# A change to a kernel

A Trainium2 kernel in raw Bass. Each change is traced through the code before it is run; then its result is given, and at the end why.

## The inputs

The reference program's inputs, by name, type and shape:

~~~text
L0_attn_x: float32 [16, 256, 128]
L0_attn_A_log: float32 [128, 16]
L0_attn_D_param: float32 [128]
L0_attn_W_bc: float32 [128, 32]
L0_attn_W_dt: float32 [128, 64]
L0_attn_W_dtproj: float32 [64, 128]
L0_attn_b_dtproj: float32 [128]
L0_ffn_gate_w: float32 [8, 128]
L0_ffn_w1: float32 [8, 128, 512]
L0_ffn_b1: float32 [8, 512]
L0_ffn_w2: float32 [8, 512, 128]
L0_ffn_b2: float32 [8, 128]
L1_attn_W_Q: float32 [128, 128]
L1_attn_W_K: float32 [128, 128]
L1_attn_W_V: float32 [128, 128]
L1_ffn_gamma: float32 [128]
L1_ffn_beta: float32 [128]
L1_ffn_Wg: float32 [8, 128]
L1_ffn_bg: float32 [8]
L1_ffn_W1: float32 [8, 512, 128]
L1_ffn_b1: float32 [8, 512]
L1_ffn_W2: float32 [8, 128, 512]
L1_ffn_b2: float32 [8, 128]
~~~

## The kernel

This version passes the check below. Parts that the changes do not touch are left out, as marked.

~~~python
from contextlib import ExitStack, contextmanager
import concourse.bass as bass
from concourse import mybir
ALU = mybir.AluOpType
ACT = mybir.ActivationFunctionType
AX_X = mybir.AxisListType.X
F32, F16, BF16 = mybir.dt.float32, mybir.dt.float16, mybir.dt.bfloat16
I32, U32 = mybir.dt.int32, mybir.dt.uint32
P = 128
SEQ, SLEN, D = 16, 256, 128
NTOK = SEQ * SLEN
TILES = NTOK // P
GROUPS = 8
TG = TILES // GROUPS
GC = TG * P
NS = 16
RANK = 64
NE = 8
HID = 512
HC = HID // P
HEADS, HD = 16, 8
LN_EPS = 1e-5
TOP_EPS = (1e-9, 1e-8)
BLOCKS = 72
FIRST = 2
BPG = BLOCKS // (GROUPS - FIRST)
ROWF = 2 * D + 2
XR = 4
assert BLOCKS >= 2 * TILES + NE - 1 and BPG % XR == 0
class Steps:
    def __init__(self, eng, sem):
        self.eng, self.sem, self.n, self.off = eng, sem, 0, 0
    def done(self, ins):
        ins.then_inc(self.sem, 1)
        self.n += 1
    def wait(self):
        self.eng.wait_ge(self.sem, self.off + self.n)
    def seq(self, ins):
        self.done(ins)
        self.wait()
    @contextmanager
    def loop(self, first, end, per):
        n0 = self.n
        with self.eng.Fori(first, end) as i:
            self.off = (i - first) * per
            yield i
        assert self.n == n0 + per, (self.n - n0, per)
        self.n, self.off = n0 + per * (end - first), 0
def hold_of(eng, held):
    return lambda: eng.sem_inc(held, 1)
def build(nc, a, out):
    ctx = ExitStack()
    with ctx:
        def sb(name, shape, dt=F32):
            return ctx.enter_context(nc.sbuf_tensor(name, shape, dt))
        def ps(name, shape, dt=F32):
            return ctx.enter_context(nc.psum_tensor(name, shape, dt))
        def sem(name):
            return ctx.enter_context(nc.semaphore(name))
        def dram(name, shape, dt):
            return nc.dram_tensor(name, shape, dt, kind="Internal").ap()
        slots_dram = [dram(f"slots{l}", [BLOCKS * P, ROWF], F16) for l in range(2)]
        NRES = 2 * NTOK
        res_dram = [dram(f"results{l}", [NRES, D], F32) for l in range(2)]
# ... lines 65 to 68 left out
        rows = sb("rows", [P, TILES, ROWF], F16)
        decay = sb("decay", [P, NS, GC])
        work = sb("work", [P, 8, GC])
        w1h = sb("w1h", [P, 2 * NE * HID], F16)
        w1l = sb("w1l", [P, 2 * NE * HID], F16)
        w2h = sb("w2h", [P, 2 * NE * HID], F16)
        w2l = sb("w2l", [P, 2 * NE * HID], F16)
        xrow = sb("xrow", [P, XR, ROWF], F16)
        xrT = sb("xrT", [P, 2, 2 * D], F16)
        hid = sb("hid", [P, 2, HID])
        hid_h = sb("hid_h", [P, 2, HID], F16)
        hid_l = sb("hid_l", [P, 2, HID], F16)
        res = sb("res", [P, XR, D])
        b1 = sb("b1", [P, 2 * NE * HC])
        idf = sb("idf", [P, P])
# ... lines 84 to 87 left out
        wbc = sb("wbc", [P, 96])
        wdt = sb("wdt", [P, RANK])
        wdp = sb("wdp", [RANK, D])
        gate = sb("gate", [P, 2, NE])
        cols = sb("cols", [P, 2 + NS])
# ... lines 93 to 105 left out
        eid = sb("eid", [1, BLOCKS], I32)
        pb = ps("pb", [P, 4, GC])
        py = ps("py", [P, GC])
        px = ps("px", [P, 2 * D], F16)
        ph = ps("ph", [P, HID])
        po = ps("po", [P, GC])
        s_x = sem("s_x")
        s_small = sem("s_small")
# ... lines 114 to 117 left out
        s_disp = [sem(f"s_disp{l}") for l in range(2)]
        s_row = [sem(f"s_row{i}") for i in range(XR)]
        s_sent = [sem(f"s_sent{i}") for i in range(XR)]
        s_back = [sem(f"s_back{i}") for i in range(2)]
        s_out = sem("s_out")
        s_pool = sem("s_pool")
        s_act = sem("s_act")
        s_dve = sem("s_dve")
# ... lines 126 to 134 left out
        s_xT = sem("s_xT")
        s_lg, s_lgout = sem("s_lg"), sem("s_lgout")
        s_bc, s_parts = sem("s_bc"), sem("s_parts")
        s_low, s_lowout = sem("s_low"), sem("s_lowout")
        s_pre = sem("s_pre")
        s_soft = sem("s_soft")
        s_delta = sem("s_delta")
        s_mask, s_rank = sem("s_mask"), sem("s_rank")
        s_expin, s_expout = sem("s_expin"), sem("s_expout")
# ... lines 144 to 151 left out
        s_yT, s_yTT = sem("s_yT"), sem("s_yTT")
        s_att = sem("s_att")
        s_xr, s_xrout = sem("s_xr"), sem("s_xrout")
        s_l1, s_gelu, s_hl = sem("s_l1"), sem("s_gelu"), sem("s_hl")
        s_l2, s_res = sem("s_l2"), sem("s_res")
        s_x1 = sem("s_x1")
        s_add = sem("s_add")
        s_xf, s_gb = sem("s_xf"), sem("s_gb")
        s_xg = sem("s_xg")
        s_qkv, s_v = sem("s_qkv"), sem("s_v")
        s_qks, s_qke = sem("s_qks"), sem("s_qke")
        s_p1, s_tsum = sem("s_p1"), sem("s_tsum")
        block = ctx.enter_context(nc.Block())
# ... lines 165 to 169 left out
        parts_f = parts[:, :].bitcast(F32)
        wqkv = parts_f[:, 0:3 * D]
        gb = parts_f[:, 3 * D:5 * D].rearrange("p (k d) -> p k d", k=2)
        fill = xrow[:, 0, :]
        tmp_a = hid_h[:, :, :].rearrange("p r c -> p (r c)").bitcast(F32)
        tmp_b = hid_l[:, :, :].rearrange("p r c -> p (r c)").bitcast(F32)
        yT = work[:, 7, :]
        xTg = work[:, 6, :]
        fill_id = fill[:, :].bitcast(I32)[:, D:D + 1]
        work_all = work[:, :, :].rearrange("p a c -> p (a c)")
        xn = work_all.rearrange("p (t c) -> p t c", c=D)
        x_all = x[:, :, :].rearrange("p t c -> p (t c)")
        xf = big[:, :].rearrange("p (t c) -> p t c", t=TILES)
        logits_all = logits[:, :, :].rearrange("p t k -> p (t k)")
        low = res[:, :, :].rearrange("p r c -> p (r c)")[0:RANK, :]
        product = decay_all.rearrange("p (k t c) -> p k t c", k=2, t=TG)
        SMALL = 13
        def ids_of(r):
            return xrow[:, r, :].bitcast(I32)[:, D:D + 1]
        def group(g):
            return bass.ds(g * GC, GC)
        def tile(g, t):
            return bass.ds(g * GC + t * P, P)
        def col(i):
            return bass.ds(i, 1)
        def blockno(l, g, j):
            return (g - FIRST) * BPG + (j + l * BLOCKS)
        def turn(l, g, j):
            return (g - FIRST) * (BPG // XR) + (j // XR + l * (BLOCKS // XR))
        def expert(e, g, j):
            return e.value_load(eid[0:1, col((g - FIRST) * BPG + j)], min_val=0, max_val=NE - 1)
        @block.sync
        def _(e):
            e.dma_start(x[:, :, :], a["x"].rearrange("(t p) d -> p t d", p=P)).then_inc(s_x, 16)
            small = [(wbc[:, 32 * q:32 * q + 32], a["W_bc"]) for q in range(3)]
            small += [(wdt[:, :], a["W_dt"]), (wdp[:, :], a["W_dtproj"]), (gate[:, 0, :], a["gate_0"]),
                      (gate[:, 1, :], a["gate_1"]), (cols[:, 0:1], a["b_dt"]),
                      (cols[:, 1:2], a["D_param"]), (cols[:, 2:2 + NS], a["A_log"]),
                      (b1[:, 0:NE * HC], a["b1_0"]), (b1[:, NE * HC:2 * NE * HC], a["b1_1"]),
                      (bgate[:, :], a["bg"].to_broadcast([P, NE]))]
            assert len(small) == SMALL
            for dst, src in small:
                e.dma_start(dst, src).then_inc(s_small, 16)
            for i in range(2 * NE):
                l, n = i // NE, i % NE
                if i >= 8:
                    e.wait_ge(s_wlo, i - 7)
                e.dma_start(stage[:, i % 8, 0:HID], a[f"w1_{l}"][n]).then_inc(s_stage[i % 8], 16)
                e.dma_start(stage[:, i % 8, HID:2 * HID], a[f"w2_{l}"][n]).then_inc(s_stage[i % 8], 16)
            e.wait_ge(s_const, 1)
            for l in range(2):
                e.dma_start(slots_dram[l].rearrange("(b p) c -> p b c", p=P),
                            fill[:, :].unsqueeze(1).to_broadcast([P, BLOCKS, ROWF])).then_inc(s_zeroed[l], 16)
            for l in range(2):
                e.wait_ge(s_disp[l], 16 * 2 * TILES)
                e.dma_start(b2, a[f"b2_{l}"].to_broadcast([P, NE * D])).then_inc(s_b2, 16)
                with e.Fori(FIRST, GROUPS) as g:
                    for j in range(BPG):
                        e.wait_ge(s_sent[j % XR], turn(l, g, j) * 16)
                        e.dma_start(xrow[:, j % XR, :], slots_dram[l][bass.ds(blockno(0, g, j) * P, P), :])\
                            .then_inc(s_row[j % XR], 16)
                for r in range(XR):
                    e.wait_ge(s_sent[r], 16 * (l + 1) * (BLOCKS // XR))
                e.wait_ge(s_att, (l + 1) * GROUPS)
                if l == 0:
                    for dst, src in ((wqkv, a["wqkv"]), (gb[:, 0, :], a["gamma"].to_broadcast([P, D])),
                                     (gb[:, 1, :], a["beta"].to_broadcast([P, D]))):
                        e.dma_start(dst, src).then_inc(s_late, 16)
                with e.Fori(0, GROUPS // 2) as pair:
                    for par in range(2):
                        gg = pair * 2
                        e.wait_ge(s_x1, gg + (par + 1 + l * GROUPS))
                        for k in range(2):
                            e.dma_start(decay[:, 2 * par + k, :].rearrange("p (t c) -> p t c", t=TG),
                                        res_dram[l][bass.ds((gg + par) * GC + k * NTOK, GC), :].rearrange(
                                            "(t p) c -> p t c", p=P)).then_inc(s_back[par], 16)
        @block.gpsimd
        def _(e):
            st = Steps(e, s_pool)
            hold = hold_of(e, s_held[0])
            e.memset(ones[:, :], 1.0).then_inc(s_ones, 1)
            e.memset(idf[:, :], 0.0)
            e.memset(idh[:, :], 0.0)
            e.memset(upper[:, :], 1.0)
            e.memset(pick[:, :], 0.0)
            e.iota(count_i[:, :], pattern=[[1, BLOCKS]], base=0, channel_multiplier=0)
            st.seq(e.memset(fill[:, :], 0.0))
            e.affine_select(out=idf[:, :], in_=idf[:, :], compare_op=ALU.not_equal, fill=1.0, base=0,
                            pattern=[[-1, P]], channel_multiplier=1)
            e.affine_select(out=idh[:, :], in_=idh[:, :], compare_op=ALU.not_equal, fill=1.0, base=0,
                            pattern=[[-1, P]], channel_multiplier=1)
            e.affine_select(out=upper[:, :], in_=upper[:, :], compare_op=ALU.is_gt, fill=0.0, base=0,
                            pattern=[[1, P]], channel_multiplier=-1)
            e.iota(fill_id, pattern=[[0, 1]], base=NRES, channel_multiplier=0)
            for q in range(3):
                st.seq(e.affine_select(out=pick[:, :], in_=pick[:, :], compare_op=ALU.not_equal, fill=1.0,
                                       base=-32 * q, pattern=[[-1, 2 * NS]], channel_multiplier=1))
            e.memset(eid[:, :], 0).then_inc(s_const, 1)
            for i in range(2 * NE):
                e.wait_ge(s_whi, i + 1)
                sl = slice(i * HID, (i + 1) * HID)
                e.tensor_tensor(w1l[:, sl], stage[:, i % 8, 0:HID], w1h[:, sl], ALU.subtract)
                e.tensor_tensor(w2l[:, sl], stage[:, i % 8, HID:2 * HID], w2h[:, sl], ALU.subtract).then_inc(s_wlo, 1)
            for l in range(2):
                if l == 1:
                    with e.Fori(0, GROUPS) as g:
                        e.wait_ge(s_xn, g + (GROUPS + 1))
                        hold()
                        e.tensor_tensor(x_all[:, group(g)], x_all[:, group(g)], work_all[:, group(g)],
                                        ALU.add).then_inc(s_add, 1)
                    e.wait_ge(s_late, 48)
                    with st.loop(0, GROUPS, 1) as g:
                        gt = xf[:, bass.ds(g * TG, TG), :]
                        e.wait_ge(s_xf, g + 1)
                        hold()
                        st.seq(e.tensor_tensor(gt, gt, gb[:, 0:1, :].to_broadcast([P, TG, D]), ALU.mult))
                        hold()
                        e.tensor_tensor(gt, gt, gb[:, 1:2, :].to_broadcast([P, TG, D]), ALU.add).then_inc(s_gb, 1)
                st.seq(e.iota(rows_id, pattern=[[P, TILES]], base=0, channel_multiplier=1))
                e.wait_ge(s_zeroed[l], 16)
                e.wait_ge(s_slot, l + 1)
                for k in range(2):
                    for t in range(TILES):
                        e.indirect_dma_start(slots_dram[l], bass.IndirectOffsetOnAxis(slot[:, k, t:t + 1], 0),
                                             rows[:, t, :], None).then_inc(s_disp[l], 16)
                    if k == 0:
                        e.wait_ge(s_disp[l], 16 * TILES)
                        st.seq(e.iota(rows_id, pattern=[[P, TILES]], base=NTOK, channel_multiplier=1))
                with e.Fori(FIRST, GROUPS) as g:
                    for j in range(BPG):
                        e.wait_ge(s_res, blockno(l, g, j) + 1)
                        hold()
                        e.indirect_dma_start(res_dram[l], bass.IndirectOffsetOnAxis(ids_of(j % XR), 0),
                                             res[:, j % XR, :], None, bounds_check=NRES - 1,
                                             oob_is_err=False).then_inc(s_sent[j % XR], 16)
        @block.scalar
        def _(e):
            st = Steps(e, s_act)
            hold = hold_of(e, s_held[1])
            e.wait_ge(s_small, 16 * SMALL)
            e.activation(avec[:, :], cols[:, 2:2 + NS], ACT.Exp).then_inc(s_aexp, 1)
            def rstd_of(n):
                e.wait_ge(s_var, n)
                st.seq(e.activation(ntmp[:, :], vare[:, :], ACT.Ln))
                e.activation(rstd[:, :], ntmp[:, :], ACT.Exp, scale=-0.5).then_inc(s_rstd, 1)
            def gate_exp(n):
                e.wait_ge(s_expin, n)
                e.activation(logits_all, logits_all, ACT.Exp).then_inc(s_expout, 1)
            rstd_of(1)
            with st.loop(0, GROUPS, 2) as g:
                e.wait_ge(s_xnT, g + 1)
                hold()
                e.copy(xT[:, group(g)], py[:, :]).then_inc(s_xT, 1)
                e.wait_ge(s_low, g + 1)
                e.copy(low, pb[0:RANK, 3, :]).then_inc(s_lowout, 1)
                e.wait_ge(s_pre, g + 1)
                st.seq(e.activation(tmp_a[:, :], ph[:, :], ACT.Abs, bias=cols[:, 0:1]))
                st.seq(e.activation(tmp_a[:, :], tmp_a[:, :], ACT.Exp, scale=-1.0))
                e.wait_ge(s_delta, g)
                e.activation(tmp_b[:, :], tmp_a[:, :], ACT.Ln, bias=1.0).then_inc(s_soft, 1)
            for i in range(2 * NE):
                e.wait_ge(s_stage[i % 8], 32 * (i // 8 + 1))
                sl = slice(i * HID, (i + 1) * HID)
                e.copy(w1h[:, sl], stage[:, i % 8, 0:HID])
                e.copy(w2h[:, sl], stage[:, i % 8, HID:2 * HID]).then_inc(s_whi, 1)
            gate_exp(1)
            def decays(g):
                for n in range(NS):
                    e.wait_ge(s_scan, g * NS + (n + 1))
                    hold()
                    e.activation(decay[:, n, :], big[:, group(g)], ACT.Exp, scale=avec[:, n:n + 1]).then_inc(s_a, 1)
            def block_in(l, g, j):
                e.wait_ge(s_xr, blockno(l, g, j) + 1)
                e.copy(xrT[:, j % 2, :], px[:, :]).then_inc(s_xrout, 1)
            def block_gelu(l, g, j):
                en = expert(e, g, j)
                e.wait_ge(s_l1, blockno(l, g, j) + 1)
                hold()
                for c in range(HC):
                    ins = e.activation(hid[:, j % 2, c * P:(c + 1) * P], ph[:, c * P:(c + 1) * P], ACT.Gelu,
                                       bias=b1[:, col(en * HC + (l * NE * HC + c))])
                ins.then_inc(s_gelu, 1)
            def blocks(l, g):
                block_in(l, g, 0)
                for j in range(BPG):
                    if j + 1 < BPG:
                        block_in(l, g, j + 1)
                    block_gelu(l, g, j)
            e.wait_ge(s_wlo, 2 * NE)
            e.wait_ge(s_avec, 1)
            decays(0)
            with e.Fori(0, FIRST) as g:
                decays(g + 1)
            with e.Fori(FIRST, GROUPS - 1) as g:
                blocks(0, g)
                decays(g + 1)
            blocks(0, GROUPS - 1)
            rstd_of(2)
            with e.Fori(0, GROUPS) as g:
                e.wait_ge(s_xnT, g + (GROUPS + 1))
                hold()
                e.copy(xT[:, group(g)], py[:, :]).then_inc(s_xT, 1)
            rstd_of(3)
            with e.Fori(0, GROUPS) as g:
                e.wait_ge(s_xnT, g + (2 * GROUPS + 1))
                e.wait_ge(s_lg, g + GROUPS)
                e.copy(tmp_a[:, :], py[:, :]).then_inc(s_xT, 1)
            gate_exp(2)
            def head_input(g):
                e.wait_ge(s_qkv, g)
                hold()
                e.copy(xTg, xT[:, group(g)]).then_inc(s_xg, 1)
            def head_exps(g):
                e.wait_ge(s_qkv, g + 1)
                e.copy(work[:, 2, :].rearrange("p (t c) -> p t c", t=TG), pb[:, :, 2 * D:3 * D]).then_inc(s_v, 1)
                for k in range(2):
                    e.wait_ge(s_qks, g * 2 + (k + 1))
                    e.activation(work[:, k, :], work[:, k, :], ACT.Exp).then_inc(s_qke, 1)
            e.wait_ge(s_topw, 2)
            with e.Fori(0, FIRST) as g:
                head_input(g)
                head_exps(g)
            with e.Fori(FIRST, GROUPS) as g:
                head_input(g)
                head_exps(g)
                blocks(1, g)
            with e.Fori(0, GROUPS) as g:
                e.wait_ge(s_x1, g + (GROUPS + 3))
                e.dma_start(out[bass.ds(g * GC, GC), :].rearrange("(t p) d -> p t d", p=P),
                            x[:, bass.ds(g * TG, TG), :]).then_inc(s_out, 16)
            e.wait_ge(s_out, 16 * GROUPS)
        @block.tensor
        def _(e):
            e.wait_ge(s_const, 1)
            e.wait_ge(s_small, 16 * SMALL)
            def to_channels(src, g):
                for t in range(TG):
                    ins = e.transpose(py[:, t * P:(t + 1) * P], src[:, tile(g, t)], idf[:, :])
                ins.then_inc(s_xnT, 1)
            def gate_logits(l, g, src):
                e.wait_ge(s_lgout, g + l * GROUPS)
                for t in range(TG):
                    ins = e.matmul(po[:, t * NE:(t + 1) * NE], src[:, tile(g, t)] if l == 0 else
                                   src[:, t * P:(t + 1) * P], gate[:, l, :], start=True, stop=True)
                ins.then_inc(s_lg, 1)
            def ranks(l):
                e.wait_ge(s_mask, l + 1)
                e.matmul(pb[:, 0, 0:TILES * NE], upper[:, :], mask[:, :], start=True, stop=True)
                e.matmul(pb[:, 1, 0:TILES * NE], ones[:, :], mask[:, :], start=True, stop=True).then_inc(s_rank, 1)
            for g in range(GROUPS):
                e.wait_ge(s_xn, g + 1)
                to_channels(work_all, g)
                e.wait_ge(s_xT, g + 1)
                gate_logits(0, g, xT)
                e.wait_ge(s_parts, g)
                e.matmul(pb[0:96, 2, :], wbc[:, :], xT[:, group(g)], start=True, stop=True).then_inc(s_bc, 1)
                e.matmul(pb[0:RANK, 3, :], wdt[:, :], xT[:, group(g)], start=True, stop=True).then_inc(s_low, 1)
                e.wait_ge(s_lowout, g + 1)
                e.wait_ge(s_delta, g)
                e.matmul(ph[:, :], wdp[:, :], low, start=True, stop=True).then_inc(s_pre, 1)
            ranks(0)
            e.wait_ge(s_slot, 1)
            def spread(g, n, bank, ready, c):
                e.matmul(pb[:, bank, :], pick[:, c + n:c + n + 1].to_broadcast([96, P]), parts[0:96, group(g)],
                         start=True, stop=True).then_inc(ready, 1)
            def b_row(g, n):
                if n >= 2:
                    e.wait_ge(s_bx, g * NS + (n - 1))
                spread(g, n, n % 2, s_bb, 0)
            def c_row(g, n):
                if n >= 2:
                    e.wait_ge(s_prod, g * NS + (n - 1))
                spread(g, n, 2 + n % 2, s_cb, NS)
            def y_sum(g, n):
                e.wait_ge(s_prod, g * NS + (n + 1))
                if n == 0:
                    e.wait_ge(s_att, g)
                e.matmul(py[:, :], idf[:, :], work[:, 4 + n % 2, :], start=(n == 0), stop=(n == NS - 1))\
                    .then_inc(s_ysum, 1)
            def block_turn(l, g, j):
                e.wait_ge(s_row[j % XR], turn(l, g, j) * 16 + 16)
                e.wait_ge(s_xrout, blockno(l, g, j))
                for k in range(2):
                    ins = e.transpose(px[:, k * D:(k + 1) * D], xrow[:, j % XR, k * D:(k + 1) * D], idh[:, :])
                ins.then_inc(s_xr, 1)
            def block_up(l, g, j):
                en = expert(e, g, j)
                e.wait_ge(s_xrout, blockno(l, g, j) + 1)
                e.wait_ge(s_gelu, blockno(l, g, j))
                xh, xl = xrT[:, j % 2, 0:D], xrT[:, j % 2, D:2 * D]
                for c in range(HC):
                    at = bass.ds(en * HID + (l * NE * HID + c * P), P)
                    o = ph[:, c * P:(c + 1) * P]
                    e.matmul(o, w1h[:, at], xh, start=True, stop=False)
                    e.matmul(o, w1h[:, at], xl, start=False, stop=False)
                    ins = e.matmul(o, w1l[:, at], xh, start=False, stop=True)
                ins.then_inc(s_l1, 1)
            def block_down(l, g, j):
                en = expert(e, g, j)
                e.wait_ge(s_hl, blockno(l, g, j) + 1)
                e.wait_ge(s_res, blockno(l, g, j))
                for c in range(HC):
                    at = bass.ds(en * HID + (l * NE * HID + c * P), P)
                    hh, hl = hid_h[:, j % 2, c * P:(c + 1) * P], hid_l[:, j % 2, c * P:(c + 1) * P]
                    e.matmul(po[:, 0:D], hh, w2h[:, at], start=(c == 0), stop=False)
                    e.matmul(po[:, 0:D], hh, w2l[:, at], start=False, stop=False)
                    ins = e.matmul(po[:, 0:D], hl, w2h[:, at], start=False, stop=(c == HC - 1))
                ins.then_inc(s_l2, 1)
            def blocks_at(l, g, i):
                if 3 <= i < 3 + BPG:
                    block_down(l, g, i - 3)
                if 1 <= i < 1 + BPG:
                    block_up(l, g, i - 1)
                if i < BPG:
                    block_turn(l, g, i)
            def scan_group(g, with_blocks):
                b_row(g, 0)
                for n in range(NS):
                    if n + 1 < NS:
                        b_row(g, n + 1)
                    c_row(g, n)
                    if n >= 2:
                        y_sum(g, n - 2)
                    if with_blocks:
                        blocks_at(0, g, n)
                y_sum(g, NS - 2)
                y_sum(g, NS - 1)
                e.wait_ge(s_yT, g + 1)
                for t in range(TG):
                    ins = e.transpose(py[:, t * P:(t + 1) * P], yT[:, t * P:(t + 1) * P], idf[:, :])
                ins.then_inc(s_yTT, 1)
            with e.Fori(0, FIRST) as g:
                scan_group(g, False)
            with e.Fori(FIRST, GROUPS) as g:
                scan_group(g, True)
            for g in range(GROUPS):
                e.wait_ge(s_xn, g + (GROUPS + 1))
                e.wait_ge(s_xT, g + GROUPS)
                to_channels(work_all, g)
            for g in range(GROUPS):
                e.wait_ge(s_gb, g + 1)
                e.wait_ge(s_xT, g + 2 * GROUPS)
                to_channels(big, g)
                e.wait_ge(s_xT, g + (2 * GROUPS + 1))
                gate_logits(1, g, tmp_a)
            ranks(1)
            e.wait_ge(s_slot, 2)
            e.wait_ge(s_late, 48)
            def head_products(g):
                e.wait_ge(s_qks, g * 2)
                e.wait_ge(s_v, g)
                e.wait_ge(s_xg, g + 1)
                for t in range(TG):
                    ins = e.matmul(pb[:, t, 0:3 * D], xTg[:, t * P:(t + 1) * P], wqkv[:, :], start=True, stop=True)
                ins.then_inc(s_qkv, 1)
            def head_sum(g):
                e.wait_ge(s_p1, g + 1)
                o = py[:, 0:TG * HD * HD].rearrange("p (t c) -> p t c", t=TG)
                for h in range(HEADS):
                    ins = e.matmul(o, idf[:, :], product[:, 0, :, h * HD * HD:(h + 1) * HD * HD],
                                   start=(h == 0), stop=(h == HEADS - 1))
                ins.then_inc(s_tsum, 1)
            with e.Fori(0, FIRST) as g:
                head_products(g)
                head_sum(g)
            with e.Fori(FIRST, GROUPS) as g:
                head_products(g)
                for i in range(BPG + 3):
                    blocks_at(1, g, i)
                    if i == 7:
                        head_sum(g)
        @block.vector
        def _(e):
            st = Steps(e, s_dve)
            hold = hold_of(e, s_held[2])
            e.sem_inc(s_scan, NS)
            e.sem_inc(s_x1, 2)
            def stats_of(src, g):
                for t in range(TG):
                    ins = e.bn_stats(stats[:, bass.ds(g * TG + t, 1), :].rearrange("p a c -> p (a c)"),
                                     src[:, tile(g, t)])
                return ins
            def moments(n):
                m_even, q_even, m_odd, q_odd = (stats[:, :, i] for i in (1, 2, 4, 5))
                e.tensor_tensor(mean[:, :], m_even, m_odd, ALU.add)
                st.seq(e.tensor_tensor(ntmp[:, :], m_even, m_odd, ALU.subtract))
                st.seq(e.tensor_tensor(ntmp[:, :], ntmp[:, :], ntmp[:, :], ALU.mult))
                st.seq(e.tensor_tensor(vare[:, :], q_even, q_odd, ALU.add))
                e.tensor_scalar(mean[:, :], mean[:, :], 0.5, None, ALU.mult)
                st.seq(e.tensor_scalar(vare[:, :], vare[:, :], 1.0 / D, LN_EPS, ALU.mult, ALU.add))
                e.scalar_tensor_tensor(out=vare[:, :], in0=ntmp[:, :], scalar=0.25, in1=vare[:, :],
                                       op0=ALU.mult, op1=ALU.add).then_inc(s_var, 1)
# ... lines 562 to 566 left out
            def normalise(dst, src, g):
                for t in range(TG):
                    ins = e.tensor_scalar(dst[:, tile(g, t)], src[:, tile(g, t)],
                                          mean[:, col(g * TG + t)],
                                          rstd[:, col(g * TG + t)], ALU.subtract, ALU.mult)
                return ins
            def split_rows(src, g):
                hi, lo = (rows[:, bass.ds(g * TG, TG), k * D:(k + 1) * D] for k in range(2))
                s3 = src[:, bass.ds(g * TG, TG), :]
                hold()
                st.seq(e.tensor_copy(hi, s3))
                st.done(e.tensor_tensor(lo, s3, hi, ALU.subtract))
            def route(l):
                full, scratch = [P, TILES, NE], [0]
                def place(n):
                    scratch[0] += n
                    return work_all[:, scratch[0] - n:scratch[0]]
                def tk(v):
                    return v.rearrange("p (t k) -> p t k", t=TILES)
# ... lines 586 to 667 left out
            with st.loop(0, GROUPS, 6) as g:
                e.wait_ge(s_lg, g + 1)
                hold()
                e.tensor_copy(logits[:, bass.ds(g * TG, TG), :],
                              po[:, 0:TG * NE].rearrange("p (t k) -> p t k", t=TG)).then_inc(s_lgout, 1)
                e.wait_ge(s_bc, g + 1)
                hold()
                pg, left = parts[0:96, group(g)], hid[0:96, 0, :]
                st.seq(e.tensor_copy(pg, pb[0:96, 2, :]))
                e.tensor_tensor(left, pb[0:96, 2, :], pg, ALU.subtract).then_inc(s_parts, 1)
                e.wait_ge(s_parts, g + 1)
                hold()
                e.tensor_copy(parts[32:64, group(g)], hid[32:64, 0, :])
                st.seq(e.tensor_copy(parts[64:96, group(g)], hid[64:96, 0, :]))
                st.seq(e.tensor_tensor(hid[64:96, 0, :], hid[64:96, 0, :], parts[64:96, group(g)], ALU.subtract))
                hold()
                st.seq(e.tensor_copy(parts[64:96, group(g)], hid[64:96, 0, :]))
                e.wait_ge(s_soft, g + 1)
                st.seq(e.tensor_scalar(big[:, group(g)], ph[:, :], cols[:, 0:1], 0.0, ALU.add, ALU.max))
                e.tensor_tensor(big[:, group(g)], big[:, group(g)], tmp_b[:, :], ALU.add).then_inc(s_delta, 1)
                st.seq(e.engine_nop())
            route(0)
            def block_split(l, g, j):
                e.wait_ge(s_gelu, blockno(l, g, j) + 1)
                st.seq(e.tensor_copy(hid_h[:, j % 2, :], hid[:, j % 2, :]))
                e.tensor_tensor(hid_l[:, j % 2, :], hid[:, j % 2, :], hid_h[:, j % 2, :], ALU.subtract).then_inc(s_hl, 1)
            def block_out(l, g, j):
                en = expert(e, g, j)
                e.wait_ge(s_l2, blockno(l, g, j) + 1)
                e.wait_ge(s_sent[j % XR], turn(l, g, j) * 16)
                e.tensor_tensor(res[:, j % XR, :], po[:, 0:D], b2[:, bass.ds(en * D, D)], ALU.add).then_inc(s_res, 1)
            def blocks_at(l, g, i):
                if 2 <= i < 2 + BPG:
                    block_split(l, g, i - 2)
                if 4 <= i < 4 + BPG:
                    block_out(l, g, i - 4)
            def scan_group(g, with_blocks):
                dx = work[:, 6, :]
                st.seq(e.tensor_tensor(dx, big[:, group(g)], xT[:, group(g)], ALU.mult))
                def drive(n):
                    e.wait_ge(s_bb, g * NS + (n + 1))
                    if n >= 2:
                        e.wait_ge(s_scan, g * NS + (n - 1 + NS))
                    e.tensor_tensor(work[:, n % 2, :], dx, pb[:, n % 2, :], ALU.mult).then_inc(s_bx, 1)
                def scan(n):
                    e.wait_ge(s_a, g * NS + (n + 1))
                    e.wait_ge(s_bx, g * NS + (n + 1))
                    if n >= 2:
                        e.wait_ge(s_prod, g * NS + (n - 1))
                    for h in range(GC // SLEN):
                        sl = slice(h * SLEN, (h + 1) * SLEN)
                        ins = e.tensor_tensor_scan(work[:, 2 + n % 2, sl], decay[:, n, sl], work[:, n % 2, sl],
                                                   0.0, ALU.mult, ALU.add)
                    ins.then_inc(s_scan, 1)
                def weigh(n):
                    e.wait_ge(s_cb, g * NS + (n + 1))
                    e.wait_ge(s_scan, g * NS + (n + 1 + NS))
                    if n >= 2:
                        e.wait_ge(s_ysum, g * NS + (n - 1))
                    e.tensor_tensor(work[:, 4 + n % 2, :], work[:, 2 + n % 2, :], pb[:, 2 + n % 2, :],
                                    ALU.mult).then_inc(s_prod, 1)
                drive(0)
                for n in range(NS):
                    if n + 1 < NS:
                        drive(n + 1)
                    scan(n)
                    if n >= 1:
                        weigh(n - 1)
                    if with_blocks:
                        blocks_at(0, g, n)
                weigh(NS - 1)
                e.wait_ge(s_ysum, g * NS + NS)
                e.scalar_tensor_tensor(out=yT, in0=xT[:, group(g)], scalar=cols[:, 1:2], in1=py[:, :],
                                       op0=ALU.mult, op1=ALU.add).then_inc(s_yT, 1)
                e.wait_ge(s_yTT, g + 1)
                e.tensor_tensor(x_all[:, group(g)], x_all[:, group(g)], py[:, :], ALU.add).then_inc(s_att, 1)
            e.wait_ge(s_b2, 16)
            with st.loop(0, FIRST, 1) as g:
                scan_group(g, False)
            with st.loop(FIRST, GROUPS, 1 + BPG) as g:
                scan_group(g, True)
            with st.loop(0, GROUPS // 2, 4) as pair:
                for par in range(2):
# ... lines 751 to 759 left out
            moments(3)
            with e.Fori(0, GROUPS) as g:
                normalise(big, work_all, g).then_inc(s_xf, 1)
            with st.loop(0, GROUPS, 2) as g:
                e.wait_ge(s_gb, g + 1)
                split_rows(xf, g)
            with e.Fori(0, GROUPS) as g:
                e.wait_ge(s_lg, g + (GROUPS + 1))
                e.tensor_tensor(logits[:, bass.ds(g * TG, TG), :],
                                po[:, 0:TG * NE].rearrange("p (t k) -> p t k", t=TG),
                                bgate[:, :].unsqueeze(1).to_broadcast([P, TG, NE]), ALU.add).then_inc(s_lgout, 1)
            e.wait_ge(s_lgout, 2 * GROUPS)
            e.wait_ge(s_add, GROUPS)
            route(1)
            q_, k_, v_, t_, o_ = (work[:, i, :] for i in range(5))
            qmax, kmax, qsum, ksum = (work[:, 5, i * 64:i * 64 + n] for i, n in enumerate((64, 32, 64, 32)))
            def heads_at(g, i):
                psq = pb[:, :, 0:D].rearrange("p t (h d) -> p t h d", d=HD)
                psk = pb[:, :, D:2 * D].rearrange("p t (h d) -> p t d h", d=HD)
                if i == 0:
                    e.wait_ge(s_v, g + 1)
                    e.tensor_reduce(qmax.rearrange("p (t h) -> p t h", t=TG), psq, AX_X, ALU.max)
                    st.seq(e.tensor_reduce(kmax.rearrange("p (t d) -> p t d", t=TG), psk, AX_X, ALU.max))
                    e.tensor_tensor(q_.rearrange("p (t h d) -> p t h d", t=TG, d=HD), psq,
                                    qmax.rearrange("p (t h) -> p t h", t=TG).unsqueeze(3).to_broadcast(
                                        [P, TG, HEADS, HD]), ALU.subtract).then_inc(s_qks, 1)
                    e.tensor_tensor(k_.rearrange("p (t h d) -> p t h d", t=TG, d=HD),
                                    pb[:, :, D:2 * D].rearrange("p t (h d) -> p t h d", d=HD),
                                    kmax.rearrange("p (t d) -> p t d", t=TG).unsqueeze(2).to_broadcast(
                                        [P, TG, HEADS, HD]), ALU.subtract).then_inc(s_qks, 1)
                if i == 1:
                    e.wait_ge(s_qke, g * 2 + 2)
                    e.tensor_reduce(qsum, q_.rearrange("p (c d) -> p c d", d=HD), AX_X, ALU.add)
                    st.seq(e.tensor_reduce(ksum.rearrange("p (t d) -> p t d", t=TG),
                                           k_.rearrange("p (t h d) -> p t d h", t=TG, d=HD), AX_X, ALU.add))
# ... lines 795 to 819 left out
                if i == 8 + TG:
# ... lines 821 to 824 left out
                    st.seq(e.tensor_tensor(o3, o3, qsum.unsqueeze(2).to_broadcast([P, TG * HEADS, HD]), ALU.mult))
                    e.tensor_tensor(x_all[:, group(g)], x_all[:, group(g)], o_, ALU.add).then_inc(s_att, 1)
            e.wait_ge(s_b2, 32)
            with st.loop(0, FIRST, 10) as g:
                for i in range(8 + TG + 1):
                    heads_at(g, i)
            with st.loop(FIRST, GROUPS, 10 + BPG) as g:
                for i in range(4 + BPG):
                    heads_at(g, i)
                    blocks_at(1, g, i)
# ... lines 835 to 837 left out
def kernel(**inputs):
# ... lines 839 to 843 left out
    def columns(b):
        return b.reshape(NE, HC, P).transpose(2, 0, 1).reshape(P, NE * HC)
# ... lines 846 to 860 left out
    aps = {k: nc.dram_tensor("in_" + k, w.shape, mybir.dt.from_np(w.dtype), kind="ExternalInput").ap()
           for k, w in arrays.items()}
    out = nc.dram_tensor("out", [NTOK, D], F32, kind="ExternalOutput").ap()
# ... lines 864 to 867 left out
~~~

## The check

Each version is built for the chip and then run in the instruction-level simulator with its race detector on. The run must end, and the outputs must be finite and agree with the reference within bounds. A version can fail by a data race, a semaphore race, a deadlock, NaN or inf, wrong values, a read of memory that it has not written, or a refusal by the build. The simulator fills memory that was never written with NaN and refuses most reads of bytes that still belong to an earlier tile. The race detector takes semaphore waits and drains, with what follows from them, as order. Queue order serves between TensorE's matmuls and transposes, except in the row-tile case below; on another engine it does not order a compute instruction's write after an earlier compute instruction's read, whatever the distance. It also counts as data races, when nothing orders them, two engines on one PSUM bank and 32-partition quadrant, reads included; two matmuls from different row tiles of one tiling mode into one bank and quadrant; and two Pool instructions in which different Q7 cores both read or both write the same 16 partitions, the cores being counted from each operand's start partition. A wait on an engine's compute instruction covers its earlier compute instructions. Most reads of SBUF or PSUM bytes last written under another tensor's name are refused, padding included.

## Change 1, to the kernel above

~~~diff
--- before.py
+++ after.py
@@ -25,7 +25,7 @@
 FIRST = 2
 BPG = BLOCKS // (GROUPS - FIRST)
 ROWF = 2 * D + 2
-XR = 4
+XR = 6
 assert BLOCKS >= 2 * TILES + NE - 1 and BPG % XR == 0
 class Steps:
     def __init__(self, eng, sem):
@@ -181,7 +181,7 @@
         x_all = x[:, :, :].rearrange("p t c -> p (t c)")
         xf = big[:, :].rearrange("p (t c) -> p t c", t=TILES)
         logits_all = logits[:, :, :].rearrange("p t k -> p (t k)")
-        low = res[:, :, :].rearrange("p r c -> p (r c)")[0:RANK, :]
+        low = res[:, :, :].rearrange("p r c -> p (r c)")[0:RANK, 0:GC]
         product = decay_all.rearrange("p (k t c) -> p k t c", k=2, t=TG)
         SMALL = 13
         def ids_of(r):
@@ -223,14 +223,19 @@
             for l in range(2):
                 e.wait_ge(s_disp[l], 16 * 2 * TILES)
                 e.dma_start(b2, a[f"b2_{l}"].to_broadcast([P, NE * D])).then_inc(s_b2, 16)
-                with e.Fori(FIRST, GROUPS) as g:
+                def block_rows(g, j, used):
+                    if used:
+                        e.wait_ge(s_sent[j % XR], turn(l, g, j) * 16)
+                    e.dma_start(xrow[:, j % XR, :], slots_dram[l][bass.ds(blockno(0, g, j) * P, P), :])\
+                        .then_inc(s_row[j % XR], 16)
+                for j in range(BPG):
+                    block_rows(FIRST, j, l * BPG + j >= XR)
+                with e.Fori(FIRST + 1, GROUPS) as g:
                     for j in range(BPG):
-                        e.wait_ge(s_sent[j % XR], turn(l, g, j) * 16)
-                        e.dma_start(xrow[:, j % XR, :], slots_dram[l][bass.ds(blockno(0, g, j) * P, P), :])\
-                            .then_inc(s_row[j % XR], 16)
+                        block_rows(g, j, True)
                 for r in range(XR):
                     e.wait_ge(s_sent[r], 16 * (l + 1) * (BLOCKS // XR))
-                e.wait_ge(s_att, (l + 1) * GROUPS)
+                e.wait_ge(s_att, (l + 1) * GROUPS + 1)
                 if l == 0:
                     for dst, src in ((wqkv, a["wqkv"]), (gb[:, 0, :], a["gamma"].to_broadcast([P, D])),
                                      (gb[:, 1, :], a["beta"].to_broadcast([P, D]))):
@@ -297,7 +302,7 @@
                         st.seq(e.iota(rows_id, pattern=[[P, TILES]], base=NTOK, channel_multiplier=1))
                 with e.Fori(FIRST, GROUPS) as g:
                     for j in range(BPG):
-                        e.wait_ge(s_res, blockno(l, g, j) + 1)
+                        e.wait_ge(s_res, blockno(l, g, j) + 2)
                         hold()
                         e.indirect_dma_start(res_dram[l], bass.IndirectOffsetOnAxis(ids_of(j % XR), 0),
                                              res[:, j % XR, :], None, bounds_check=NRES - 1,
@@ -306,6 +311,8 @@
         def _(e):
             st = Steps(e, s_act)
             hold = hold_of(e, s_held[1])
+            for free in (s_xrout, s_gelu, s_v):
+                e.sem_inc(free, 1)
             e.wait_ge(s_small, 16 * SMALL)
             e.activation(avec[:, :], cols[:, 2:2 + NS], ACT.Exp).then_inc(s_aexp, 1)
             def rstd_of(n):
@@ -325,7 +332,7 @@
                 e.wait_ge(s_pre, g + 1)
                 st.seq(e.activation(tmp_a[:, :], ph[:, :], ACT.Abs, bias=cols[:, 0:1]))
                 st.seq(e.activation(tmp_a[:, :], tmp_a[:, :], ACT.Exp, scale=-1.0))
-                e.wait_ge(s_delta, g)
+                e.wait_ge(s_delta, g + 1)
                 e.activation(tmp_b[:, :], tmp_a[:, :], ACT.Ln, bias=1.0).then_inc(s_soft, 1)
             for i in range(2 * NE):
                 e.wait_ge(s_stage[i % 8], 32 * (i // 8 + 1))
@@ -343,6 +350,7 @@
                 e.copy(xrT[:, j % 2, :], px[:, :]).then_inc(s_xrout, 1)
             def block_gelu(l, g, j):
                 en = expert(e, g, j)
+                e.wait_ge(s_hl, blockno(l, g, j) + 1)
                 e.wait_ge(s_l1, blockno(l, g, j) + 1)
                 hold()
                 for c in range(HC):
@@ -376,14 +384,14 @@
                 e.copy(tmp_a[:, :], py[:, :]).then_inc(s_xT, 1)
             gate_exp(2)
             def head_input(g):
-                e.wait_ge(s_qkv, g)
+                e.wait_ge(s_qkv, g + 1)
                 hold()
                 e.copy(xTg, xT[:, group(g)]).then_inc(s_xg, 1)
             def head_exps(g):
-                e.wait_ge(s_qkv, g + 1)
+                e.wait_ge(s_qkv, g + 2)
                 e.copy(work[:, 2, :].rearrange("p (t c) -> p t c", t=TG), pb[:, :, 2 * D:3 * D]).then_inc(s_v, 1)
                 for k in range(2):
-                    e.wait_ge(s_qks, g * 2 + (k + 1))
+                    e.wait_ge(s_qks, g * 2 + (k + 2))
                     e.activation(work[:, k, :], work[:, k, :], ACT.Exp).then_inc(s_qke, 1)
             e.wait_ge(s_topw, 2)
             with e.Fori(0, FIRST) as g:
@@ -400,6 +408,7 @@
             e.wait_ge(s_out, 16 * GROUPS)
         @block.tensor
         def _(e):
+            e.sem_inc(s_qkv, 1)
             e.wait_ge(s_const, 1)
             e.wait_ge(s_small, 16 * SMALL)
             def to_channels(src, g):
@@ -407,7 +416,8 @@
                     ins = e.transpose(py[:, t * P:(t + 1) * P], src[:, tile(g, t)], idf[:, :])
                 ins.then_inc(s_xnT, 1)
             def gate_logits(l, g, src):
-                e.wait_ge(s_lgout, g + l * GROUPS)
+                if g + l > 0:
+                    e.wait_ge(s_lgout, g + l * GROUPS)
                 for t in range(TG):
                     ins = e.matmul(po[:, t * NE:(t + 1) * NE], src[:, tile(g, t)] if l == 0 else
                                    src[:, t * P:(t + 1) * P], gate[:, l, :], start=True, stop=True)
@@ -421,11 +431,12 @@
                 to_channels(work_all, g)
                 e.wait_ge(s_xT, g + 1)
                 gate_logits(0, g, xT)
-                e.wait_ge(s_parts, g)
+                if g > 0:
+                    e.wait_ge(s_parts, g)
                 e.matmul(pb[0:96, 2, :], wbc[:, :], xT[:, group(g)], start=True, stop=True).then_inc(s_bc, 1)
                 e.matmul(pb[0:RANK, 3, :], wdt[:, :], xT[:, group(g)], start=True, stop=True).then_inc(s_low, 1)
                 e.wait_ge(s_lowout, g + 1)
-                e.wait_ge(s_delta, g)
+                e.wait_ge(s_delta, g + 1)
                 e.matmul(ph[:, :], wdp[:, :], low, start=True, stop=True).then_inc(s_pre, 1)
             ranks(0)
             e.wait_ge(s_slot, 1)
@@ -443,19 +454,19 @@
             def y_sum(g, n):
                 e.wait_ge(s_prod, g * NS + (n + 1))
                 if n == 0:
-                    e.wait_ge(s_att, g)
+                    e.wait_ge(s_att, g + 1)
                 e.matmul(py[:, :], idf[:, :], work[:, 4 + n % 2, :], start=(n == 0), stop=(n == NS - 1))\
                     .then_inc(s_ysum, 1)
             def block_turn(l, g, j):
                 e.wait_ge(s_row[j % XR], turn(l, g, j) * 16 + 16)
-                e.wait_ge(s_xrout, blockno(l, g, j))
+                e.wait_ge(s_xrout, blockno(l, g, j) + 1)
                 for k in range(2):
                     ins = e.transpose(px[:, k * D:(k + 1) * D], xrow[:, j % XR, k * D:(k + 1) * D], idh[:, :])
                 ins.then_inc(s_xr, 1)
             def block_up(l, g, j):
                 en = expert(e, g, j)
-                e.wait_ge(s_xrout, blockno(l, g, j) + 1)
-                e.wait_ge(s_gelu, blockno(l, g, j))
+                e.wait_ge(s_xrout, blockno(l, g, j) + 2)
+                e.wait_ge(s_gelu, blockno(l, g, j) + 1)
                 xh, xl = xrT[:, j % 2, 0:D], xrT[:, j % 2, D:2 * D]
                 for c in range(HC):
                     at = bass.ds(en * HID + (l * NE * HID + c * P), P)
@@ -466,8 +477,8 @@
                 ins.then_inc(s_l1, 1)
             def block_down(l, g, j):
                 en = expert(e, g, j)
-                e.wait_ge(s_hl, blockno(l, g, j) + 1)
-                e.wait_ge(s_res, blockno(l, g, j))
+                e.wait_ge(s_hl, blockno(l, g, j) + 3)
+                e.wait_ge(s_res, blockno(l, g, j) + 1)
                 for c in range(HC):
                     at = bass.ds(en * HID + (l * NE * HID + c * P), P)
                     hh, hl = hid_h[:, j % 2, c * P:(c + 1) * P], hid_l[:, j % 2, c * P:(c + 1) * P]
@@ -476,17 +487,18 @@
                     ins = e.matmul(po[:, 0:D], hl, w2h[:, at], start=False, stop=(c == HC - 1))
                 ins.then_inc(s_l2, 1)
             def blocks_at(l, g, i):
-                if 3 <= i < 3 + BPG:
-                    block_down(l, g, i - 3)
                 if 1 <= i < 1 + BPG:
                     block_up(l, g, i - 1)
                 if i < BPG:
                     block_turn(l, g, i)
+                if 3 <= i < 3 + BPG:
+                    block_down(l, g, i - 3)
             def scan_group(g, with_blocks):
                 b_row(g, 0)
+                b_row(g, 1)
                 for n in range(NS):
-                    if n + 1 < NS:
-                        b_row(g, n + 1)
+                    if n + 2 < NS:
+                        b_row(g, n + 2)
                     c_row(g, n)
                     if n >= 2:
                         y_sum(g, n - 2)
@@ -516,8 +528,8 @@
             e.wait_ge(s_slot, 2)
             e.wait_ge(s_late, 48)
             def head_products(g):
-                e.wait_ge(s_qks, g * 2)
-                e.wait_ge(s_v, g)
+                e.wait_ge(s_qks, g * 2 + 1)
+                e.wait_ge(s_v, g + 1)
                 e.wait_ge(s_xg, g + 1)
                 for t in range(TG):
                     ins = e.matmul(pb[:, t, 0:3 * D], xTg[:, t * P:(t + 1) * P], wqkv[:, :], start=True, stop=True)
@@ -544,6 +556,9 @@
             hold = hold_of(e, s_held[2])
             e.sem_inc(s_scan, NS)
             e.sem_inc(s_x1, 2)
+            e.sem_inc(s_hl, 2)
+            for free in (s_delta, s_res, s_att, s_qks):
+                e.sem_inc(free, 1)
             def stats_of(src, g):
                 for t in range(TG):
                     ins = e.bn_stats(stats[:, bass.ds(g * TG + t, 1), :].rearrange("p a c -> p (a c)"),
@@ -688,19 +703,18 @@
                 st.seq(e.engine_nop())
             route(0)
             def block_split(l, g, j):
-                e.wait_ge(s_gelu, blockno(l, g, j) + 1)
+                e.wait_ge(s_gelu, blockno(l, g, j) + 2)
                 st.seq(e.tensor_copy(hid_h[:, j % 2, :], hid[:, j % 2, :]))
                 e.tensor_tensor(hid_l[:, j % 2, :], hid[:, j % 2, :], hid_h[:, j % 2, :], ALU.subtract).then_inc(s_hl, 1)
             def block_out(l, g, j):
                 en = expert(e, g, j)
                 e.wait_ge(s_l2, blockno(l, g, j) + 1)
-                e.wait_ge(s_sent[j % XR], turn(l, g, j) * 16)
                 e.tensor_tensor(res[:, j % XR, :], po[:, 0:D], b2[:, bass.ds(en * D, D)], ALU.add).then_inc(s_res, 1)
             def blocks_at(l, g, i):
+                if 4 <= i < 4 + BPG:
+                    block_out(l, g, i - 4)
                 if 2 <= i < 2 + BPG:
                     block_split(l, g, i - 2)
-                if 4 <= i < 4 + BPG:
-                    block_out(l, g, i - 4)
             def scan_group(g, with_blocks):
                 dx = work[:, 6, :]
                 st.seq(e.tensor_tensor(dx, big[:, group(g)], xT[:, group(g)], ALU.mult))
@@ -777,7 +791,7 @@
                 psq = pb[:, :, 0:D].rearrange("p t (h d) -> p t h d", d=HD)
                 psk = pb[:, :, D:2 * D].rearrange("p t (h d) -> p t d h", d=HD)
                 if i == 0:
-                    e.wait_ge(s_v, g + 1)
+                    e.wait_ge(s_v, g + 2)
                     e.tensor_reduce(qmax.rearrange("p (t h) -> p t h", t=TG), psq, AX_X, ALU.max)
                     st.seq(e.tensor_reduce(kmax.rearrange("p (t d) -> p t d", t=TG), psk, AX_X, ALU.max))
                     e.tensor_tensor(q_.rearrange("p (t h d) -> p t h d", t=TG, d=HD), psq,
~~~

### Trace

1. Hunks in order.
- XR 4 to 6: `xrow`, `res`, `s_row`, `s_sent`, and every `j % XR` and `j // XR`.
- `low` is cut to columns 0:GC.
- Sync: `block_rows` peels group FIRST and drops the `s_sent` wait where `used` is false; the `s_att` wait is +1.
- Pool: `s_res` wait +2 instead of +1.
- ACT: `sem_inc` of 1 on `s_xrout`, `s_gelu`, `s_v`; waits on `s_delta`, `s_qkv`, `s_qks` move up 1; `block_gelu` gains a wait on `s_hl`.
- PE: `sem_inc(s_qkv, 1)`; zero waits on `s_lgout` and `s_parts` are guarded; `s_delta`, `s_att`, `s_xrout`, `s_gelu`, `s_res`, `s_qks`, `s_v` waits +1; `s_hl` wait +2; `block_down` is issued after up and turn; `b_row` runs two ahead.
- DVE: `s_hl` starts at 2; `s_delta`, `s_res`, `s_att`, `s_qks` at 1; `s_gelu` and `s_v` waits +1; `block_out` loses its `s_sent` wait and precedes `block_split`.

2. Shapes. BPG is 72 // 6 = 12 and 12 % 6 = 0, so the assertion holds. `res` flattens to 768 columns; the 0:512 cut makes `low` [64, 512], matching `pb[0:RANK, 3, :]` and the matmul into `ph`. Growth per partition is 2 * 516 = 1032 bytes for `xrow` and 2 * 512 = 1024 for `res`, 2056 in all. The printed large tensors leave the total high, but declarations of `x`, `big`, `parts` and others are left out, so the total cannot be formed.

3. Ring counts. `turn` is (g-2)*2 + j//6 + 12*l. For l=0, g=2, j=0..5 the slots have no earlier block, and `used` is false. For j=6 the wait is 16, met by block 0's scatter. For g=3, j=0 it is 32, two scatters. For g=7, j=11 it is 11*16 = 176. For l=1, j=0, `used` is 12 >= 6, wait 192, which is the end-of-layer target 16*12. PE waits `turn*16 + 16`. Each `s_row` or `s_sent` has one DMA in flight, since load b+6 waits for scatter b; the counts are exact.

4. Does dropping `e.wait_ge(s_sent[j % XR], ...)` from `block_out` leave `res` unprotected? Block b writes the slot that scatter b-6 reads. Load b waits for that scatter's full 16, then `s_row` admits `block_turn(b)`, `s_xr` the ACT copy, `s_xrout` the up matmuls, `s_l1` the gelu, `s_gelu` the split, `s_hl` the down, and `s_l2` this write. The order follows from the load's wait. For the first six blocks the old bytes are `low`: the PE read increments `s_pre`, ACT waits for it and increments `s_soft`, and DVE waits for that before `route(0)`.

5. Is `xrow` safe with the peeled waits? Slots 4 and 5 are first written by the loads and then read. Slot 0 also carries `fill`; the old wait for the first load was on value 0, so it ordered nothing that is now lost.

6. Offset waits, all printed users. `s_xrout`: turn(b) waits b+1, so copies 0..b-1 are done and `px` is free; up(b) waits b+2, copy b done. `s_gelu`: up(b) waits b+1, gelu(b-1) has read `ph`; split waits b+2. `s_res`: down(b) waits b+1, out(b-1) has read `po`; Pool waits b+2. `s_att`: y_sum waits g+1; sync waits 9 and 17. `s_delta`: both waits g+1; at g=0 the initial 1 meets them. `s_qkv`: head_input waits g+1 for g products, head_exps g+2. `s_v`: products wait g+1, heads g+2. `s_qks`: products wait 2g+1; exps wait 2g+k+2, so 2 and 3 at g=0. Each initial increment is on the engine that makes the later ones, so another engine's increment cannot meet the wait.

7. `hid` reuse. PE now issues up(b) before down(b-2), so what keeps gelu(b) off `hid[b%2]` while split(b-2) reads it? `e.wait_ge(s_hl, b + 1)` against a start of 2 requires b-1 splits, 0..b-2. At b=0 and 1 it is met at once; at b=2 it needs 3, split(0). The increment sits on the subtraction, whose wait also covers the copy. Down(b) waits b+3, split b finished.

8. `hid_h` and `hid_l` reuse. Split(b) overwrites the halves that down(b-2) reads, and s_gelu no longer implies that down. DVE at i=b+2 first runs out(b-2), which waits `s_l2` of b-1, so down(b-2) is complete. At b=2: i=4 runs out(0), then split(2). At a group edge, i=15 ran out(11) before the next group's split. Down(b-2) had itself waited for split(b-2), so DVE's own read before this write is ordered too.

9. `xrT` reuse: copy(b) waits `s_xr` b+1; turn(b) is issued after up(b-1), hence after up(b-2), and the Trainium skill's tensor-engine page says matmuls complete in program order. Up(b-2) has therefore finished reading that half.

10. Deadlock over blocks. At PE iteration n: up(n-1) needs copy(n-1) and gelu(n-2). ACT issues in(b+1) before gelu(b): in(n-1) needs turn(n-1) from iteration n-1, gelu(n-2) needs up(n-2) from iteration n-1 and split(n-4). Turn(n) needs in(n-1). Down(n-3) needs split(n-3), DVE iteration n-1, and out(n-4), DVE iteration n, which needs down(n-4) from PE n-1. Placing out before split adds out(n-4) before split(n-2); no later PE work is required. First trips: turn(0); up(0), turn(1); up(1), turn(2); up(2), turn(3), down(0), with split(0) at DVE i=2. Last: PE n=14 does down(11), DVE i=15 out(11). No cycle.

11. `b_row(n+2)` writes bank n%2 after waiting g*16+n+1 on `s_bx`, drives 0..n, so drive(n) has read the bank. At n=0: wait 1, drive(0), which needs only b_row(0). At n=7: wait 8. At n=13: b_row(15) waits 14, drive(13). Drive(n) lies in DVE iteration n-1; the preceding DVE iteration n-2 needs c_row(n-3), down(n-6) and up(n-4), all issued earlier. At a new group, banks 0 and 1 are free because y_sum(15) waited for weigh(15), which follows every drive. At the first group `s_slot` closes the rank reads.

12. Scan with decays: decays(g) precede blocks(0,g) on ACT, so the `s_a` wait of scan(n) is never behind this group's gelus. The new gelu wait asks only for split(b-2), before the scans that follow.

13. Layer 1: PE i=7 does up(6), turn(7), down(4), then `head_sum`. DVE through i=8 needs down(4) and up(6), both before it. Middle parts of `heads_at` and the combine are left out and are not guessed at; the printed placement relative to `head_sum` holds the same block work as before.

14. Operands: no new instruction puts Pool or a DMA on PSUM; dtypes are unchanged. Removed zero waits ordered nothing.

15. Weighing: no fault follows from the printed lines. The riskiest new access is split(b) writing `hid_h[:, j % 2, :]` after PE's reorder; `e.wait_ge(s_l2, blockno(l, g, j) + 1)` in the preceding `block_out` closes it. Residual risk is the unseen space total and unseen waits on offset semaphores. The forecast is a pass.

Verdict before the run: it passes the check (chance of passing: 85 in 100).

### Result

The version passed the check.

## Why change 1 passed

A near version failed with a data race:

~~~text
RaceCondition: Single-core race (core 0)
WRITE(hid) without proper synchronization with prior op READ(hid) which is DVE instruction #424, but this WRITE is only synchronized with DVE instructions through #422.
Prior Instruction I-7768 : DVE TensorTensor wait:S[s_dve]>=R[DVE_tmp_7765] out=[dt.float16@hid_l_set:[[1024, 128], [1, 512]]] in=[dt.float32@hid_set:[[1024, 128], [1, 512]], dt.float16@hid_h_set:[[1024, 128], [1, 512]]] op=AluOpType.subtract  update:S[s_hl]++1
[cut]
~~~

From that version to this one (the hunks that bear on the fault; 15 others are left out):

~~~diff
--- before.py
+++ after.py
@@ -344,4 +351,5 @@
             def block_gelu(l, g, j):
                 en = expert(e, g, j)
+                e.wait_ge(s_hl, blockno(l, g, j) + 1)
                 e.wait_ge(s_l1, blockno(l, g, j) + 1)
                 hold()
@@ -467,6 +478,6 @@
             def block_down(l, g, j):
                 en = expert(e, g, j)
-                e.wait_ge(s_hl, blockno(l, g, j) + 1)
-                e.wait_ge(s_res, blockno(l, g, j))
+                e.wait_ge(s_hl, blockno(l, g, j) + 3)
+                e.wait_ge(s_res, blockno(l, g, j) + 1)
                 for c in range(HC):
                     at = bass.ds(en * HID + (l * NE * HID + c * P), P)
@@ -546,4 +557,7 @@
             e.sem_inc(s_scan, NS)
             e.sem_inc(s_x1, 2)
+            e.sem_inc(s_hl, 2)
+            for free in (s_delta, s_res, s_att, s_qks):
+                e.sem_inc(free, 1)
             def stats_of(src, g):
                 for t in range(TG):
@@ -696,11 +710,10 @@
                 en = expert(e, g, j)
                 e.wait_ge(s_l2, blockno(l, g, j) + 1)
-                e.wait_ge(s_sent[j % XR], turn(l, g, j) * 16)
                 e.tensor_tensor(res[:, j % XR, :], po[:, 0:D], b2[:, bass.ds(en * D, D)], ALU.add).then_inc(s_res, 1)
             def blocks_at(l, g, i):
+                if 4 <= i < 4 + BPG:
+                    block_out(l, g, i - 4)
                 if 2 <= i < 2 + BPG:
                     block_split(l, g, i - 2)
-                if 4 <= i < 4 + BPG:
-                    block_out(l, g, i - 4)
             def scan_group(g, with_blocks):
                 dx = work[:, 6, :]
~~~

The riskiest place is `block_gelu` writing `hid[:, j % 2, :]` while DVE's subtraction in `block_split`, two blocks earlier, may still read that half. In the original order PE issued `block_down(b-2)` before `block_up(b)`. Its `s_hl` wait passed through `s_l1` to the gelu, and that protected `hid`.

The near version lacks the gelu's own wait. The hunks shown do not touch PE's `blocks_at`, but the race implies the new PE order, up and turn before down, since in the old order `block_down(b-2)` would have waited for split b-2 before `block_up(b)`. Before up(b) PE's `s_hl` waits have then reached only split b-3. The message fits this: a WRITE of `hid` is synchronised only through DVE #422, while #424, the subtraction that increments `s_hl`, still reads it. The part of the message shown does not print the writer; the only printed instruction that writes `hid` after a `block_split` is the Gelu activation.

Here `e.wait_ge(s_hl, blockno(l, g, j) + 1)`, with `e.sem_inc(s_hl, 2)`, demands b-1 real splits, 0 to b-2. `block_down` moves to +3 to match. The same reorder exposes `hid_h` and `hid_l`: split b overwrites what down b-2 reads. Putting `block_out` before `block_split` closes that, since out(b-2) waits `s_l2` for b-1. That second hazard was not reported by the near run.

The deciding rule, from the check, is that semaphore waits and what follows from them give order between engines.

On a chip. No chip run of this version is shown, and a pass in the simulator leaves that open.

The trace in hindsight. Step 7 decided it: it names the reordered `block_up` and `block_down`, and counts the `s_hl` wait, which at b=2 needs 3 and so split(0). That is exactly the race of the near version. Step 8 closes the matching hazard on `hid_h` and `hid_l`, though step 15 ranks it above the `hid` write that the near version reported. Step 4 is false in one detail: `low` is 512 columns and covers only slots 0 to 3 of `res`, so the old bytes are `low` for the first four blocks and not for the first six. Slots 4 and 5 have no earlier printed use, so its conclusion stands. Steps 2 and 13 rested partly on left-out lines: the space total, and the middle of `heads_at`. The pass settles both for the simulator: the build found room, and no deadlock or semaphore race came from an unseen wait on a raised semaphore.

To carry over. When one engine's issue order changes so that a producer step overtakes a consumer step, list the buffer reuses that were ordered only through the overtaken step or its waits, and check that each is still covered by a wait with the right count.
